# A change to a kernel

A Trainium2 kernel in raw Bass. Each change is traced through the code before it is run; then its result is given, and at the end why.

## The inputs

The reference program's inputs, by name, type and shape:

~~~text
L0_attn_x: float32 [8, 256, 128]
L0_attn_in_w: float32 [256, 128]
L0_attn_in_b: float32 [256]
L0_attn_conv_w: float32 [256, 1, 4]
L0_attn_conv_b: float32 [256]
L0_attn_xp_w: float32 [32, 256]
L0_attn_xp_b: float32 [32]
L0_attn_out_w: float32 [128, 16]
L0_attn_out_b: float32 [128]
L0_ffn_w1_w: float32 [512, 128]
L0_ffn_w1_s: float32 [512]
L0_ffn_w2_w: float32 [512, 128]
L0_ffn_w2_s: float32 [512]
L0_ffn_h1_w: float32 [512, 512]
L0_ffn_h1_s: float32 [512]
L0_ffn_h2_w: float32 [512, 512]
L0_ffn_h2_s: float32 [512]
L0_ffn_w3_w: float32 [128, 512]
L0_ffn_w3_s: float32 [128]
L1_attn_wq: float32 [128, 1024]
L1_attn_wk: float32 [128, 1024]
L1_attn_wv: float32 [128, 1024]
L1_attn_wo: float32 [1024, 128]
L1_attn_W1: float32 [16, 64, 64]
L1_attn_b1: float32 [16, 1, 64]
L1_attn_theta: float32 [16, 64, 1]
L1_attn_theta_bias: float32 [16, 1, 1]
L1_attn_alpha: float32 [64]
L1_attn_gamma: float32 [16, 1, 64]
L1_attn_beta: float32 [16, 1, 64]
L1_ffn_gate_w: float32 [8, 128]
L1_ffn_gate_b: float32 [8]
L1_ffn_w1: float32 [8, 128, 512]
L1_ffn_b1: float32 [8, 512]
L1_ffn_w2: float32 [8, 512, 128]
L1_ffn_b2: float32 [8, 128]
L1_ffn_sw1: float32 [128, 512]
L1_ffn_sb1: float32 [512]
L1_ffn_sw2: float32 [512, 128]
L1_ffn_sb2: float32 [128]
~~~

## The kernel

This version passes the check below. Parts that the changes do not touch are left out, as marked.

~~~python
from contextlib import ExitStack
import concourse.bass as bass
from concourse import mybir
F32 = mybir.dt.float32
I32 = mybir.dt.int32
U32 = mybir.dt.uint32
ALU = mybir.AluOpType
ACT = mybir.ActivationFunctionType
AX_X = mybir.AxisListType.X
P = 128
BATCH, SEQ, D = 8, 256, 128
TOK = BATCH * SEQ
NB = 512
NBLK = TOK // NB
BPB = NB // SEQ
HID = 512
KC = HID // P
DI, NST, TAPS = 256, 16, 4
DC = DI // P
PAD = TAPS - 1
NH, HD, CH = 16, 64, 64
NCH = SEQ // CH
NQ = NH // 2
QD = NQ * HD
EXP = 8
NE = EXP + 1
LN_EPS, TTT_EPS, TOPK_EPS = 1e-5, 1e-6, 1e-6
COLS = {}
_at = 0
for _name, _n in (("in_b", DC), ("conv_w", DC * TAPS), ("conv_b", DC), ("w1_s", KC), ("w2_s", KC),
# ... lines 31 to 35 left out
NCOLS = _at
M_CENTER, M_MEAN, M_NEG, M_VAR, M_IDENT = range(5)
class Signal:
    def __init__(self, sem, per):
        self.sem, self.per = sem, per
    def at(self, i, k):
        return i * self.per + (k + self.per)
    def before(self, i, k):
        return i * self.per + k
def build(nc, a, out):
    with ExitStack() as ctx:
        def sb(name, shape, dt=F32):
            return ctx.enter_context(nc.sbuf_tensor(name, shape, dt))
        def sem(name):
            return ctx.enter_context(nc.semaphore(name))
        credited = []
        def signal(name, per):
            s = Signal(sem(name), per)
            credited.append(s)
            return s
        x_sb = sb("x_sb", [P, TOK])
        xn = sb("xn", [P, TOK])
        mats = sb("mats", [P, 5 * P])
        cols = sb("cols", [P, NCOLS])
        eps_ln = sb("eps_ln", [P, 2])
        def mat(n):
            return mats[:, n * P:(n + 1) * P]
        def col(name, k=0, n=1, rows=P):
            return cols[0:rows, COLS[name][0] + k:COLS[name][0] + k + n]
        in_w = sb("in_w", [P, DI])
        l0 = sb("l0", [P, 2 * KC * HID + 2 * HID + KC * D])
        h1 = l0[:, 0:KC * HID].rearrange("p (k n) -> p k n", k=KC)
        h2 = l0[:, KC * HID:2 * KC * HID].rearrange("p (k n) -> p k n", k=KC)
        w1, w2 = (l0[:, 2 * KC * HID + n * HID:2 * KC * HID + (n + 1) * HID] for n in range(2))
        w3 = l0[:, 2 * KC * HID + 2 * HID:].rearrange("p (k n) -> p k n", k=KC)
        xp_w = sb("xp_w", [P, DC, 96])
        xp_row = sb("xp_row", [1, 96 + NB])
        out_w = sb("out_w", [NST, D])
        wq = sb("wq", [P, NH * HD])
        wk = sb("wk", [P, NH * HD])
        wt = sb("wt", [P, NH * HD])
        wo = sb("wo", [P, NQ, D])
        mw1 = sb("mw1", [P, NE, HID])
        mw2 = sb("mw2", [P, NE * KC, D])
        mb2 = sb("mb2", [EXP, D])
        gate_w = sb("gate_w", [P, EXP])
        wqo = sb("wqo", [P, D])
        w_th = sb("w_th", [P, NH])
        be_wo = sb("be_wo", [P, 1])
        w_init = sb("w_init", [P, QD])
        e_init = sb("e_init", [P, NH * HD])
        gg = sb("gg", [P, NH * HD])
        gb = sb("gb", [P, NH * HD])
        work = sb("work", [P, 12288])
        used = [0]
        def cut(n):
            used[0] += n
            assert used[0] <= 12288
            return work[:, used[0] - n:used[0]]
# ... lines 95 to 100 left out
        ssm = cut(5 * NB).rearrange("p (c n) -> p c n", c=5)
# ... lines 102 to 107 left out
        hid = cut(2 * KC * NB).rearrange("p (e f n) -> p e f n", e=2, f=KC)
        xb = sb("xb", [P, NB])
        combT = sb("combT", [EXP, NB])
        comb_bc = sb("comb_bc", [P, EXP, NB])
        xh, gx, eg, esum, ktok = (l0[:, n * NH * HD:(n + 1) * NH * HD] for n in range(5))
        wqT, wkT = comb_bc[:, 0:2], comb_bc[:, 2:4]
        sq2 = sb("sq2", [P, NH * HD])
        ttok = sb("ttok", [P, 2, NH * HD])
        sq = sb("sq", [P, NH * HD])
        wst = sb("wst", [P, BPB, QD])
        macc = sb("macc", [P, NB])
        mtmp = sb("mtmp", [P, NB])
        osb = l0[:, 5 * NH * HD:5 * NH * HD + NB]
        small = sb("small", [P, 400])
        pstat = small[:, 0:16]
        idx = sb("idx", [P, 4, 8], U32)
        ps = ctx.enter_context(nc.psum_tensor("ps", [P, 8 * NB], F32))
        def bank(n, rows=P, a0=0):
            return ps[a0:a0 + rows, n * NB:(n + 1) * NB]
        comb_dram = nc.dram_tensor("comb_dram", (EXP, NB), F32, kind="Internal").ap()
        ld_x, ld_small, ld_a, ld_b, ld_c = (sem(n) for n in ("ld_x", "ld_small", "ld_a", "ld_b", "ld_c"))
        ld_m = sem("ld_m")
        PREP = 12
        CLOADS = 12 * 16
        eps_set, pads_set = sem("eps_set"), sem("pads_set")
        stand, stand_dve = sem("stand"), sem("stand_dve")
        ln_centred, ln_sq, ln_var, ln_sd, ln_rs = (
            sem(n) for n in ("ln_centred", "ln_sq", "ln_var", "ln_sd", "ln_rs"))
        ln_out = signal("ln_out", 1)
# ... lines 137 to 151 left out
        a_o = signal("a_o", 1)
        a_w3 = signal("a_w3", 1)
        a_res = signal("a_res", 2)
        a_step = sem("a_step")
        p_dve, p_pe, p_pool = sem("p_dve"), sem("p_pe"), sem("p_pool")
        b_xb = signal("b_xb", 1)
        b_gate = signal("b_gate", 1)
        b_gz = signal("b_gz", 2)
        b_th = signal("b_th", 2)
        b_comb = signal("b_comb", 1)
        b_ct = signal("b_ct", 1)
        b_ctc = signal("b_ctc", 1)
        b_cst = signal("b_cst", 16)
        b_cbc = signal("b_cbc", 16)
        NRING = 2 * NQ + 6 * NCH + NE * KC
        r_pe = signal("r_pe", NRING)
        RA = 2 * NQ + 4 * NCH + NE * KC
# ... lines 169 to 190 left out
        m_mul = signal("m_mul", NE)
        m_add = signal("m_add", NE - 1)
        t_out = signal("t_out", 1)
        t_res = signal("t_res", 2)
        t_dma = signal("t_dma", 16)
        b_step = sem("b_step")
        BSTEPS = 12 + 17 * NCH
        RING0 = 4
        ring = [("k", q, r_act) for q in range(NQ)]
        def ring_pair(kind, c, who):
            return [(kind, (c, p), who) for p in range(2)]
        def ring_up(e):
            return [("up", (e, f), r_act) for f in range(KC)]
# ... lines 204 to 220 left out
        assert sum(r[2] is r_act for r in ring) == RA
        def ring_bank(kind, which):
            return RING0 + ring_no[(kind, which)] % 3
        def by_parity(t, p):
            return t[:, :].rearrange("p (q h d) -> p h q d", h=2, d=HD)[:, p]
        def by_batch(t):
            return t.rearrange("p (b c k) -> p b c k", b=BPB, c=NCH)
        def by_chunk(t):
            return t.rearrange("p (c b k) -> p b c k", b=BPB, c=NCH)
        def over_d(t):
            return t.unsqueeze(2).to_broadcast([P, NQ, HD])
        def qd(t):
            return t.rearrange("p (q d) -> p q d", q=NQ)
        def blk(i):
            return bass.ds(i * NB, NB)
        block = ctx.enter_context(nc.Block())
        @block.sync
        def _(sp):
            for s in credited:
                sp.sem_inc(s.sem, s.per)
            sp.dma_start(mats[:, :], a["mats"]).then_inc(ld_x, 16)
            sp.dma_start(x_sb[:, :], a["xT"]).then_inc(ld_x, 16)
            sp.dma_start(cols[:, :], a["cols"]).then_inc(ld_small, 16)
            sp.dma_start(in_w[:, :], a["in_w"]).then_inc(ld_a, 16)
            sp.dma_start(w1[:, :], a["w1"]).then_inc(ld_a, 16)
            sp.dma_start(w2[:, :], a["w2"]).then_inc(ld_a, 16)
            sp.dma_start(xp_w[:, :, :], a["xp_w"]).then_inc(ld_a, 16)
            sp.dma_start(xp_row[:, :], a["xp_row"]).then_inc(ld_a, 16)
            sp.dma_start(out_w[:, :], a["out_w"]).then_inc(ld_a, 16)
            sp.dma_start(h1[:, :, :], a["h1"]).then_inc(ld_b, 16)
            sp.dma_start(h2[:, :, :], a["h2"]).then_inc(ld_b, 16)
            sp.dma_start(w3[:, :, :], a["w3"]).then_inc(ld_b, 16)
            for dst, name in ((wq, "wq"), (wk, "wk"), (wt, "wv"), (mb2, "mb2"), (gate_w, "gate_w"),
                              (w_init, "w_init")):
                sp.dma_start(dst[:, :], a[name]).then_inc(ld_c, 16)
            sp.dma_start(e_init[:, :], a["e_init"]).then_inc(ld_c, 16)
            sp.dma_start(wo[:, :, :], a["wo"]).then_inc(ld_c, 16)
            sp.dma_start(gg[:, :], a["gamma_row"].partition_broadcast(P)).then_inc(ld_c, 16)
            sp.dma_start(gb[:, :], a["beta_row"].partition_broadcast(P)).then_inc(ld_c, 16)
            sp.dma_start(comb_bc[:, 0:2, :], a["wqT"]).then_inc(ld_c, 16)
            sp.dma_start(comb_bc[:, 2:4, :], a["wkT"]).then_inc(ld_c, 16)
            sp.dma_start(mw1[:, :, :], a["mw1"]).then_inc(ld_m, 16)
            sp.dma_start(mw2[:, :, :], a["mw2"]).then_inc(ld_m, 16)
            with sp.Fori(0, NBLK) as i:
                sp.wait_ge(b_ctc.sem, b_ctc.at(i, 1))
                sp.wait_ge(b_cbc.sem, b_cbc.before(i, 16))
                sp.dma_start(comb_dram, combT[:, :]).then_inc(b_cst.sem, 16)
                sp.wait_ge(b_cst.sem, b_cst.at(i, 16))
                sp.wait_ge(m_mul.sem, m_mul.before(i, NE))
                sp.dma_start(comb_bc[:, :, :], comb_dram.partition_broadcast(P)).then_inc(b_cbc.sem, 16)
                sp.wait_ge(t_res.sem, t_res.at(i, 2))
                sp.dma_start(out[:, bass.ds(i * NB, NB)], osb[:, :]).then_inc(t_dma.sem, 16)
            sp.wait_ge(t_dma.sem, t_dma.at(NBLK - 1, 16))
        @block.gpsimd
        def _(pool):
            pool.memset(eps_ln[:, 0:1], LN_EPS).then_inc(eps_set, 1)
            pool.memset(eps_ln[:, 1:2], TTT_EPS).then_inc(eps_set, 1)
            pool.memset(hpad[:, :, :, 0:PAD], 0.0).then_inc(pads_set, 1)
            pool.memset(small[:, 384:400], -0.5).then_inc(eps_set, 1)
            pool.wait_ge(eps_set, 3)
            pool.wait_ge(ld_c, CLOADS)
            pool.tensor_tensor(wt[:, :], wk[:, :], wt[:, :], ALU.subtract).then_inc(p_pool, 1)
            pool.tensor_tensor(gb[:, :], gg[:, :], gb[:, :], ALU.mult).then_inc(p_pool, 1)
            pool.wait_ge(p_pool, 2)
            pool.tensor_tensor(wt[:, :], wt[:, :], gg[:, :], ALU.mult).then_inc(p_pool, 1)
            pool.wait_ge(p_pool, 3)
            pool.tensor_tensor(gg[:, :], gg[:, :], gg[:, :], ALU.mult).then_inc(p_pool, 1)
            pool.wait_ge(p_pool, 4)
            with pool.Fori(0, NBLK) as i:
                def query_deviations(c):
                    pool.wait_ge(q_ve.sem, q_ve.at(i, c + 1))
                    pool.tensor_tensor(small[:, 240:256], small[:, 224:240], small[:, 384:400],
                                       ALU.pow).then_inc(q_r.sem, 1)
                for c in range(NCH):
                    pool.wait_ge(z_ve.sem, z_ve.at(i, c + 1))
                    pool.wait_ge(w_dve.sem, w_dve.before(i, 2 * c + 2) if c == 0 else w_dve.at(i, 2 * c))
                    pool.tensor_tensor(small[:, 16:32], small[:, 0:16], small[:, 384:400],
                                       ALU.pow).then_inc(z_r.sem, 1)
                    h = slice(0, QD)
                    pool.wait_ge(z_xh.sem, z_xh.at(i, 2 * c + 1))
                    pool.tensor_tensor(qd(gx[:, h]), qd(xh[:, h]), by_parity(gg, 0),
                                       ALU.mult).then_inc(z_gm.sem, 1)
                    pool.wait_ge(z_gm.sem, z_gm.at(i, c + 1))
                    pool.wait_ge(r_dve.sem, r_dve.at(i, taken_no[("t", (c, 0))]))
                    pool.tensor_tensor(gx[:, h], gx[:, h], ttok[:, c % 2, h], ALU.add).then_inc(z_gx.sem, 1)
                    if c:
                        query_deviations(c - 1)
                    pool.wait_ge(z_s2.sem, z_s2.at(i, c + 1))
                    pool.tensor_tensor(qd(sq[:, h]), qd(xh[:, h]), over_d(small[:, 48:56]),
                                       ALU.mult).then_inc(z_u.sem, 1)
                    if c:
                        pool.wait_ge(q_pe.sem, q_pe.at(i, 2 * c))
                    for p in range(2):
                        pool.wait_ge(z_eg.sem, z_eg.at(i, 2 * c + 1 + p))
                        pool.tensor_tensor(by_parity(esum, 1 - p), by_parity(e_init if c == 0 else esum, 1 - p),
                                           by_parity(eg, 1 - p), ALU.add).then_inc(z_es.sem, 1)
                query_deviations(NCH - 1)
        @block.tensor
        def _(pe):
            def layernorm(turn):
                base = turn * NBLK
                with pe.Fori(0, NBLK) as i:
                    pe.matmul(ps[:, bass.ds(i * 2 * NB, NB)], mat(M_CENTER), x_sb[:, blk(i)],
                              start=True, stop=True).then_inc(ln_centred, 1)
                with pe.Fori(0, NBLK) as i:
                    pe.wait_ge(ln_sq, i + base + 1)
                    pe.matmul(ps[:, bass.ds(i * 2 * NB + NB, NB)], mat(M_MEAN), lsq[:, bass.ds(i * 2 * NB, NB)],
                              start=True, stop=True).then_inc(ln_var, 1)
            pe.wait_ge(ld_x, 32)
            layernorm(0)
            pe.wait_ge(ln_out.sem, ln_out.at(NBLK - 1, 1))
            pe.wait_ge(ld_a, 6 * 16)
            with pe.Fori(0, NBLK) as i:
                for m in range(DC):
                    pe.wait_ge(a_g2.sem, a_g2.before(i, 2 + m + 1))
                    pe.matmul(bank(m), in_w[:, m * P:(m + 1) * P], xn[:, blk(i)],
                              start=True, stop=True).then_inc(a_in.sem, 1)
                for m in range(KC):
                    b = (2 + 2 * m) % 8
                    if m == 0:
                        pe.wait_ge(a_res.sem, a_res.before(i, 2))
                    if m == 1:
                        pe.wait_ge(a_g2.sem, a_g2.before(i, 2))
                    if m == 3:
                        pe.wait_ge(a_pad.sem, a_pad.at(i, DC))
                    pe.matmul(bank(b), w1[:, m * P:(m + 1) * P], xn[:, blk(i)], start=True, stop=True)
                    pe.matmul(bank(b + 1), w2[:, m * P:(m + 1) * P], xn[:, blk(i)],
                              start=True, stop=True).then_inc(a_w12.sem, 1)
                pe.wait_ge(ld_b, 3 * 16)
                pe.wait_ge(a_u.sem, a_u.at(i, 2))
                for k in range(KC):
                    pe.wait_ge(a_u.sem, a_u.at(i, k + 1))
                    for m in range(KC):
                        mm = pe.matmul(bank(2 + m), h1[:, k, m * P:(m + 1) * P], u0[:, k],
                                       start=(k == 0), stop=(k == KC - 1), skip_group_check=True)
                        if k == KC - 1:
                            mm.then_inc(a_h1.sem, 1)
                for k in range(KC):
                    pe.wait_ge(a_g1.sem, a_g1.at(i, k + 1))
                    for m in range(KC):
                        mm = pe.matmul(bank((6 + m) % 8), h2[:, k, m * P:(m + 1) * P], g1[:, k],
                                       start=(k == 0), stop=(k == KC - 1), skip_group_check=True)
                        if k == KC - 1:
                            mm.then_inc(a_h2.sem, 1)
                pe.wait_ge(a_hs.sem, a_hs.at(i, DC))
                for k in range(DC):
                    pe.matmul(bank(3, 96), xp_w[:, k], hs[:, k], start=(k == 0), stop=False)
                pe.matmul(bank(3, 96), xp_row[:, 0:96], xp_row[:, 96:96 + NB], start=False,
                          stop=True).then_inc(a_xp.sem, 1)
                for k in range(KC):
                    pe.wait_ge(a_g2.sem, a_g2.at(i, k + 1))
                    mm = pe.matmul(bank(2), w3[:, k], g2[:, k], start=(k == 0), stop=(k == KC - 1))
                mm.then_inc(a_w3.sem, 1)
                pe.wait_ge(a_y.sem, a_y.at(i, BPB))
                pe.matmul(bank(4), out_w[:, :], ssm[0:NST, 4], start=True, stop=True).then_inc(a_o.sem, 1)
            pe.wait_ge(ld_c, CLOADS)
            for q in range(NQ):
                pe.matmul(bank(6)[:, 0:P], wqT[:, q // 4, (q % 4) * P:(q % 4 + 1) * P], wo[:, q],
                          start=(q == 0), stop=(q == NQ - 1))
            for q in range(NQ):
                pe.matmul(bank(7)[:, 0:1], wo[:, q], col("beta", q), start=(q == 0), stop=(q == NQ - 1))
            for q in range(NQ):
                mm = pe.matmul(bank(7)[:, NH:2 * NH].rearrange("p (h q) -> p q h", h=2)[:, q],
                               wkT[:, q // 4, (q % 4) * P:(q % 4 + 1) * P], col("theta", 2 * q, 2),
                               start=True, stop=True)
            mm.then_inc(p_pe, 1)
            pe.wait_ge(a_res.sem, a_res.at(NBLK - 1, 2))
            pe.wait_ge(p_dve, 3)
            layernorm(1)
            pe.wait_ge(ln_out.sem, ln_out.at(2 * NBLK - 1, 1))
            pe.wait_ge(p_dve, PREP)
            pe.wait_ge(p_pool, 4)
            pe.wait_ge(ld_m, 2 * 16)
            with pe.Fori(0, NBLK) as i:
                def free(kind, which):
                    n = ring_no[(kind, which)] - 3
                    if n < 0:
                        n = max(m for m in range(-3, 0) if (m + NRING) % 3 == (n + 3) % 3)
                    k, w, s = ring[n]
                    pe.wait_ge(s.sem, (s.before if n < 0 else s.at)(i, taken_no[(k, w)]))
                    return bank(ring_bank(kind, which))
                def tokens(c):
                    return xb[:, c * P:(c + 1) * P]
                def project_targets(c):
                    for p in range(2):
                        pe.matmul(free("t", (c, p)), tokens(c), by_parity(wt, p), start=True,
                                  stop=True).then_inc(r_pe.sem, 1)
                def turn(kind, c, pair):
                    for s in range(2):
                        to = free(kind, (c, s))
                        for n in range(4):
                            mm = pe.transpose(to[:, n * P:(n + 1) * P], pair(4 * s + n), mat(M_IDENT))
                        mm.then_inc(r_pe.sem, 1)
                def turn_queries(c):
                    pe.wait_ge(q_n.sem, q_n.at(i, 2 * c + 2))
                    turn("v", c, lambda q: sq2[:, q * P:(q + 1) * P])
                def up(e):
                    for f in range(KC):
                        pe.matmul(free("up", (e, f)), mw1[:, e, f * P:(f + 1) * P], xn[:, blk(i)],
                                  start=True, stop=True).then_inc(r_pe.sem, 1)
                def down(e):
                    pe.wait_ge(m_mul.sem, m_mul.at(i, e) if e else m_mul.before(i, NE))
                    for f in range(KC):
                        pe.wait_ge(r_act.sem, r_act.at(i, taken_no[("up", (e, f))]))
                        mm = pe.matmul(bank(7), mw2[:, e * KC + f], hid[:, e % 2, f], start=(f == 0),
                                       stop=(f == KC - 1))
                    mm.then_inc(m_pe.sem, 1)
                def through(to, sums, x, w, c, done):
                    for p in range(2):
                        pe.matmul(bank(to + p), mat(M_NEG), by_parity(sums, p), start=True, stop=False,
                                  skip_group_check=True)
                        for q in range(NQ):
                            for b in range(BPB):
                                r = slice(64 * p, 64 * p + 64)
                                at = (to + p) * NB + q * HD
                                fr = c * P + b * CH
                                mm = pe.matmul(ps[64 * b:64 * b + 64, at:at + HD], x[r, q, fr:fr + CH],
                                               w(r, b, q), start=False, stop=True, skip_group_check=True)
                        mm.then_inc(done.sem, 1)
                pe.wait_ge(b_xb.sem, b_xb.at(i, 1))
                pe.wait_ge(t_res.sem, t_res.before(i, 2))
                for j in range(NB // P):
                    pe.matmul(ps[:, j * EXP:(j + 1) * EXP], xb[:, j * P:(j + 1) * P], gate_w[:, :],
                              start=True, stop=True)
                for c in range(NCH):
                    mm = pe.matmul(ps[:, 64 + c * NH:64 + (c + 1) * NH], tokens(c), w_th[:, :],
                                   start=True, stop=True)
                mm.then_inc(b_gate.sem, 1)
                for q in range(NQ):
                    pe.matmul(free("k", q), wk[:, q * P:(q + 1) * P], xb[:, :], start=True,
                              stop=True).then_inc(r_pe.sem, 1)
                pe.wait_ge(b_comb.sem, b_comb.at(i, 1))
                for j in range(NB // P):
                    mm = pe.transpose(ps[0:EXP, NB + j * P:NB + (j + 1) * P],
                                      small[:, 96 + 8 * j:104 + 8 * j], mat(M_IDENT))
                mm.then_inc(b_ct.sem, 1)
                project_targets(0)
                pe.wait_ge(b_gz.sem, b_gz.at(i, 2))
                pe.wait_ge(b_ctc.sem, b_ctc.at(i, 1))
                def keys_through(c):
                    if c:
                        pe.wait_ge(z_es.sem, z_es.at(i, 2 * c))
                        pe.wait_ge(w_dve.sem, w_dve.at(i, 2 * c))
                        through(0, esum, xkT, lambda r, b, q: wst[r, b, q * HD:(q + 1) * HD], c, z_pe)
                    else:
                        pe.wait_ge(r_act.sem, r_act.at(i, taken_no[("k", NQ - 1)]))
                        through(0, e_init, xkT, lambda r, b, q: w_init[r, q * HD:(q + 1) * HD], c, z_pe)
                def queries_through(c):
                    pe.wait_ge(w_dve.sem, w_dve.at(i, 2 * c + 2))
                    pe.wait_ge(z_es.sem, z_es.at(i, 2 * c + 2))
                    if c == 0:
                        pe.wait_ge(r_act.sem, r_act.at(i, taken_no[("q", NQ - 1)]))
                    through(2, esum, xqT, lambda r, b, q: wst[r, b, q * HD:(q + 1) * HD], c, q_pe)
                keys_through(0)
                for q in range(NQ):
                    pe.matmul(free("q", q), wq[:, q * P:(q + 1) * P], xb[:, :], start=True,
                              stop=True).then_inc(r_pe.sem, 1)
                for c in range(NCH):
                    turn("kt", c, lambda q: xkT[:, q, c * P:(c + 1) * P])
                    if c + 1 < NCH:
# ... lines 481 to 489 left out
                    for b in range(BPB):
                        for q in range(NQ):
                            for p in range(2):
                                r = slice(64 * b, 64 * b + 64)
                                nat = slice((2 * q + p) * HD, (2 * q + p + 1) * HD)
                                mm = pe.matmul(ps[64 * p:64 * p + 64, (2 + b) * NB + q * HD:(2 + b) * NB + (q + 1) * HD],
                                               ktok[r, nat], eg[r, nat], start=True, stop=True,
                                               skip_group_check=True)
                        mm.then_inc(w_pe.sem, 1)
                    down(2 * c + 1)
                    if c + 1 < NCH:
# ... lines 501 to 513 left out
            def layernorm(turn):
                base = turn * NBLK
                with act.Fori(0, NBLK) as i:
                    act.wait_ge(ln_centred, i + base + 1)
                    act.activation(lsq[:, bass.ds(i * 2 * NB, NB)], ps[:, bass.ds(i * 2 * NB, NB)],
                                   ACT.Square).then_inc(ln_sq, 1)
                with act.Fori(0, NBLK) as i:
                    act.wait_ge(ln_var, i + base + 1)
                    act.activation(lsq[:, bass.ds(i * 2 * NB + NB, NB)], ps[:, bass.ds(i * 2 * NB + NB, NB)],
                                   ACT.Sqrt, bias=eps_ln[:, 0:1]).then_inc(ln_sd, 1)
# ... lines 524 to 559 left out
                def take(kind, which):
                    act.wait_ge(r_pe.sem, r_pe.at(i, ring_no[(kind, which)] + 1))
                    return bank(ring_bank(kind, which))
                def keys_by_token(c):
                    for p in range(2):
                        src = take("kt", (c, p))
                        act.wait_ge(w_pe.sem, w_pe.at(i, 2 * c) if c else w_pe.before(i, 2 * NCH))
                        act.activation(ktok[:, p * QD:(p + 1) * QD], src, ACT.Copy).then_inc(r_act.sem, 1)
                def queries_turned(c):
                    for s in range(2):
                        act.activation(xqT[:, 4 * s:4 * s + 4, c * P:(c + 1) * P],
                                       take("v", (c, s)).rearrange("p (q t) -> p q t", q=4),
                                       ACT.Copy).then_inc(r_act.sem, 1)
                def query_squares(c):
                    for p in range(2):
                        act.wait_ge(q_pe.sem, q_pe.at(i, 2 * c + p + 1))
                        act.activation(sq2[:, p * QD:(p + 1) * QD], bank(2 + p), ACT.Square)\
                            .then_inc(q_sq.sem, 1)
                def gelus(e):
                    act.wait_ge(m_pe.sem, m_pe.at(i, e - 1) if e >= 2 else m_pe.before(i, NE))
                    for f in range(KC):
                        act.activation(hid[:, e % 2, f], take("up", (e, f)), ACT.Gelu,
                                       bias=col("b1", e * KC + f)).then_inc(r_act.sem, 1)
# ... lines 583 to 611 left out
        def _(dve):
            tt, ts, stt = dve.tensor_tensor, dve.tensor_scalar, dve.scalar_tensor_tensor
            def layernorm(turn):
                base = turn * NBLK
                with dve.Fori(0, NBLK) as i:
                    dve.wait_ge(ln_sd, i + base + 1)
                    dev = lsq[:, bass.ds(i * 2 * NB + NB, NB)]
                    dve.reciprocal(dev, dev).then_inc(ln_rs, 1)
                with dve.Fori(0, NBLK) as i:
                    dve.wait_ge(ln_rs, i + base + 1)
                    dev = lsq[:, bass.ds(i * 2 * NB + NB, NB)]
                    o = by_chunk(xn[:, blk(i)]) if turn else xn[:, blk(i)]
                    centred = ps[:, bass.ds(i * 2 * NB, NB)]
                    tt(o, by_batch(centred) if turn else centred, by_batch(dev) if turn else dev, ALU.mult)\
                        .then_inc(ln_out.sem, 1)
# ... lines 627 to 661 left out
            def step(ins):
                done[0] += 1
                ins.then_inc(p_dve, 1)
                dve.wait_ge(p_dve, done[0])
            dve.wait_ge(ld_c, CLOADS)
            dve.wait_ge(p_pe, 1)
            step(dve.tensor_copy(wqo[:, :], bank(6)[:, 0:P]))
# ... lines 669 to 684 left out
            assert done[0] == PREP
            layernorm(1)
            dve.wait_ge(ln_out.sem, ln_out.at(2 * NBLK - 1, 1))
            dve.wait_ge(p_pool, 4)
            with dve.Fori(0, NBLK) as i:
                n_steps = [0]
                def link(ins):
                    n_steps[0] += 1
                    ins.then_inc(b_step, 1)
                    dve.wait_ge(b_step, i * BSTEPS + n_steps[0])
                def link_later(ins):
                    n_steps[0] += 1
                    return ins.then_inc(b_step, 1) and n_steps[0]
                def after(n):
                    dve.wait_ge(b_step, i * BSTEPS + n)
                def take(kind, which):
                    dve.wait_ge(r_pe.sem, r_pe.at(i, ring_no[(kind, which)] + 1))
                    return bank(ring_bank(kind, which))
                def targets(c):
                    for p in range(2):
                        src = take("t", (c, p))
                        tt(qd(ttok[:, c % 2, p * QD:(p + 1) * QD]), qd(src), by_parity(gb, p),
                           ALU.add).then_inc(r_dve.sem, 1)
                def query_variances(c):
                    v2 = small[:, 224:240]
                    for p in range(2):
                        dve.wait_ge(q_sq.sem, q_sq.at(i, 2 * c + p + 1))
                        ins = dve.tensor_reduce(v2[:, 8 * p:8 * p + 8], qd(sq2[:, p * QD:(p + 1) * QD]), AX_X, ALU.add)
                    link(ins)
                    ts(v2, v2, 1.0 / HD, TTT_EPS, ALU.mult, ALU.add).then_inc(q_ve.sem, 1)
                def normalise_queries(c):
                    dve.wait_ge(q_r.sem, q_r.at(i, c + 1))
                    for p in range(2):
                        tt(by_parity(sq2, p), qd(bank(2 + p)), over_d(small[:, 240 + 8 * p:248 + 8 * p]),
                           ALU.mult).then_inc(q_n.sem, 1)
                def mix(e):
                    dve.wait_ge(m_pe.sem, m_pe.at(i, e + 1))
                    if e == 0:
                        dve.wait_ge(b_cbc.sem, b_cbc.at(i, 16))
                        dve.wait_ge(t_res.sem, t_res.before(i, 2))
                        tt(macc[:, :], bank(7), comb_bc[:, 0], ALU.mult).then_inc(m_mul.sem, 1)
                        return
                    if e >= 2:
                        dve.wait_ge(m_add.sem, m_add.at(i, e - 1))
                    if e < EXP:
                        tt(mtmp[:, :], bank(7), comb_bc[:, e], ALU.mult).then_inc(m_mul.sem, 1)
                    else:
                        ts(mtmp[:, :], bank(7), col("sb2"), 0.1, ALU.add, ALU.mult).then_inc(m_mul.sem, 1)
                    dve.wait_ge(m_mul.sem, m_mul.at(i, e + 1))
                    tt(macc[:, :], macc[:, :], mtmp[:, :], ALU.add).then_inc(m_add.sem, 1)
                dve.tensor_copy(xb[:, :], xn[:, blk(i)]).then_inc(b_xb.sem, 1)
                dve.wait_ge(b_gate.sem, b_gate.at(i, 1))
                tt(small[:, 224:256].rearrange("p (j e) -> p j e", e=EXP),
                   ps[:, 0:32].rearrange("p (j e) -> p j e", e=EXP),
                   col("gate_b", 0, EXP).unsqueeze(1).to_broadcast([P, 4, EXP]), ALU.add).then_inc(b_gz.sem, 1)
                tt(small[:, 256:320].rearrange("p (c h) -> p c h", h=NH),
                   ps[:, 64:128].rearrange("p (c h) -> p c h", h=NH),
                   col("theta_bias", 0, NH).unsqueeze(1).to_broadcast([P, NCH, NH]), ALU.add).then_inc(b_gz.sem, 1)
                dve.wait_ge(b_th.sem, b_th.at(i, 2))
                score = small[:, 320:352]
# ... lines 745 to 849 left out
def kernel(**v):
# ... lines 851 to 854 left out
    def A(n):
        return v["L0_attn_" + n]
    def M(n):
        return v["L0_ffn_" + n]
    def T(n):
        return v["L1_attn_" + n]
    def E(n):
        return v["L1_ffn_" + n]
    f = np.float32
    def chunks(w, n):
        return w.reshape(n, P, -1).transpose(1, 0, 2)
# ... lines 866 to 870 left out
    packed = {
# ... lines 872 to 879 left out
        "alpha": np.tile(T("alpha"), 2).reshape(P, 1),
        "inv_index": np.tile(f(1) / np.arange(1, CH + 1, dtype=f), 2).reshape(P, 1),
# ... lines 882 to 887 left out
        at, n = COLS[name]
# ... lines 889 to 893 left out
    xp_w = np.zeros((P, DC, 96), f)
    xw = A("xp_w").T.reshape(DC, P, 2 * NST).transpose(1, 0, 2)
    xp_w[:, :, 0:16], xp_w[:, :, 32:48], xp_w[:, :, 64:80] = xw[:, :, 0:16], xw[:, :, 16:32], 1
    xp_row = np.zeros((1, 96 + NB), f)
    xp_row[0, 0:16], xp_row[0, 32:48], xp_row[0, 96:] = A("xp_b")[0:16], A("xp_b")[16:32], 1
    e_init = np.zeros((P, NH * HD), f)
    e_init[0] = e_init[64] = T("b1").reshape(NH * HD)
    arrays = {
        "xT": A("x").reshape(TOK, D).T, "mats": mats, "cols": cols,
        "in_w": A("in_w").T, "w1": M("w1_w").T, "w2": M("w2_w").T,
        "h1": chunks(M("h1_w").T, KC), "h2": chunks(M("h2_w").T, KC), "w3": chunks(M("w3_w").T, KC),
        "xp_w": xp_w, "xp_row": xp_row, "out_w": A("out_w").T,
        "wq": T("wq"), "wk": T("wk"), "wv": T("wv"), "wo": chunks(T("wo"), NQ),
        "wqT": chunks(T("wq").T, NQ).reshape(P, 2, NB), "wkT": chunks(T("wk").T, NQ).reshape(P, 2, NB),
        "gamma_row": T("gamma").reshape(NH * HD), "beta_row": T("beta").reshape(NH * HD),
        "w_init": T("W1").reshape(NQ, P, HD).transpose(1, 0, 2).reshape(P, QD),
        "e_init": e_init,
# ... lines 911 to 916 left out
    for name, x in arrays.items():
        x = np.ascontiguousarray(x)
        fed["in_" + name] = x
        aps[name] = nc.dram_tensor("in_" + name, x.shape, mybir.dt.from_np(x.dtype), kind="ExternalInput").ap()
    out = nc.dram_tensor("out", (D, TOK), F32, kind="ExternalOutput").ap()
# ... lines 922 to 925 left out
~~~

## The check

Each version is built for the chip and then run in the instruction-level simulator with its race detector on. The run must end, and the outputs must be finite and agree with the reference within bounds. A version can fail by a data race, a semaphore race, a deadlock, NaN or inf, wrong values, a read of memory that it has not written, or a refusal by the build. The simulator fills memory that was never written with NaN and refuses most reads of bytes that still belong to an earlier tile.

## Change 1, to the kernel above

~~~diff
--- before.py
+++ after.py
@@ -2,7 +2,7 @@
 import concourse.bass as bass
 from concourse import mybir
 F32 = mybir.dt.float32
-I32 = mybir.dt.int32
+F32R = mybir.dt.float32r
 U32 = mybir.dt.uint32
 ALU = mybir.AluOpType
 ACT = mybir.ActivationFunctionType
@@ -24,6 +24,8 @@
 QD = NQ * HD
 EXP = 8
 NE = EXP + 1
+NSPLIT = 1
+MIXES = 2
 LN_EPS, TTT_EPS, TOPK_EPS = 1e-5, 1e-6, 1e-6
 COLS = {}
 _at = 0
@@ -57,31 +59,27 @@
         xn = sb("xn", [P, TOK])
         mats = sb("mats", [P, 5 * P])
         cols = sb("cols", [P, NCOLS])
-        eps_ln = sb("eps_ln", [P, 2])
         def mat(n):
             return mats[:, n * P:(n + 1) * P]
         def col(name, k=0, n=1, rows=P):
             return cols[0:rows, COLS[name][0] + k:COLS[name][0] + k + n]
-        in_w = sb("in_w", [P, DI])
         l0 = sb("l0", [P, 2 * KC * HID + 2 * HID + KC * D])
         h1 = l0[:, 0:KC * HID].rearrange("p (k n) -> p k n", k=KC)
         h2 = l0[:, KC * HID:2 * KC * HID].rearrange("p (k n) -> p k n", k=KC)
         w1, w2 = (l0[:, 2 * KC * HID + n * HID:2 * KC * HID + (n + 1) * HID] for n in range(2))
         w3 = l0[:, 2 * KC * HID + 2 * HID:].rearrange("p (k n) -> p k n", k=KC)
-        xp_w = sb("xp_w", [P, DC, 96])
-        xp_row = sb("xp_row", [1, 96 + NB])
-        out_w = sb("out_w", [NST, D])
-        wq = sb("wq", [P, NH * HD])
-        wk = sb("wk", [P, NH * HD])
-        wt = sb("wt", [P, NH * HD])
+        wq = sb("wq", [P, 2, NH * HD], F32R)
+        wk = sb("wk", [P, 2, NH * HD], F32R)
+        wt = sb("wt", [P, 2, NH * HD], F32R)
+        mw1_s = sb("mw1_s", [P, 2, NSPLIT, HID], F32R)
+        xb_s = sb("xb_s", [P, 2, NB], F32R)
         wo = sb("wo", [P, NQ, D])
-        mw1 = sb("mw1", [P, NE, HID])
+        mw1 = sb("mw1", [P, NE - NSPLIT, HID])
         mw2 = sb("mw2", [P, NE * KC, D])
         mb2 = sb("mb2", [EXP, D])
         gate_w = sb("gate_w", [P, EXP])
         wqo = sb("wqo", [P, D])
         w_th = sb("w_th", [P, NH])
-        be_wo = sb("be_wo", [P, 1])
         w_init = sb("w_init", [P, QD])
         e_init = sb("e_init", [P, NH * HD])
         gg = sb("gg", [P, NH * HD])
@@ -108,9 +106,8 @@
         hid = cut(2 * KC * NB).rearrange("p (e f n) -> p e f n", e=2, f=KC)
         xb = sb("xb", [P, NB])
         combT = sb("combT", [EXP, NB])
-        comb_bc = sb("comb_bc", [P, EXP, NB])
+        comb_bc = sb("comb_bc", [P, MIXES, NB])
         xh, gx, eg, esum, ktok = (l0[:, n * NH * HD:(n + 1) * NH * HD] for n in range(5))
-        wqT, wkT = comb_bc[:, 0:2], comb_bc[:, 2:4]
         sq2 = sb("sq2", [P, NH * HD])
         ttok = sb("ttok", [P, 2, NH * HD])
         sq = sb("sq", [P, NH * HD])
@@ -119,18 +116,31 @@
         mtmp = sb("mtmp", [P, NB])
         osb = l0[:, 5 * NH * HD:5 * NH * HD + NB]
         small = sb("small", [P, 400])
+        in_w = xb[:, 0:DI]
+        xp_w = xb[:, DI:DI + DC * 96].rearrange("p (k n) -> p k n", k=DC)
+        xp_b = mtmp[0:1, 0:96]
+        ones = macc[0:1, :]
+        out_w = mtmp[0:NST, P:P + D]
         pstat = small[:, 0:16]
+        be_wo = small[:, 381:382]
+        eps_ln = small[:, 379:381]
+        wqT = ttok[:, 0].rearrange("p (q n) -> p q n", q=NQ)
+        wkT = ttok[:, 1].rearrange("p (q n) -> p q n", q=NQ)
+        wk_f, wq_f, wv_f = sq2[:, :], sq[:, :], wst[:, :, :].rearrange("p b n -> p (b n)")
+        mw1_f = [comb_bc[:, n] for n in range(MIXES)]
+        mw1_f += [t[:, n * HID:(n + 1) * HID] for t in (wk_f, wq_f, wv_f) for n in range(2)]
         idx = sb("idx", [P, 4, 8], U32)
         ps = ctx.enter_context(nc.psum_tensor("ps", [P, 8 * NB], F32))
         def bank(n, rows=P, a0=0):
             return ps[a0:a0 + rows, n * NB:(n + 1) * NB]
         comb_dram = nc.dram_tensor("comb_dram", (EXP, NB), F32, kind="Internal").ap()
         ld_x, ld_small, ld_a, ld_b, ld_c = (sem(n) for n in ("ld_x", "ld_small", "ld_a", "ld_b", "ld_c"))
-        ld_m = sem("ld_m")
+        ld_m, ld_s = sem("ld_m"), sem("ld_s")
+        P_FREE, P_POOL = 9, 10 + 2 * NSPLIT
         PREP = 12
         CLOADS = 12 * 16
         eps_set, pads_set = sem("eps_set"), sem("pads_set")
-        stand, stand_dve = sem("stand"), sem("stand_dve")
+        stand, stand_dve, stand_sp = sem("stand"), sem("stand_dve"), sem("stand_sp")
         ln_centred, ln_sq, ln_var, ln_sd, ln_rs = (
             sem(n) for n in ("ln_centred", "ln_sq", "ln_var", "ln_sd", "ln_rs"))
         ln_out = signal("ln_out", 1)
@@ -154,7 +164,7 @@
         a_res = signal("a_res", 2)
         a_step = sem("a_step")
         p_dve, p_pe, p_pool = sem("p_dve"), sem("p_pe"), sem("p_pool")
-        b_xb = signal("b_xb", 1)
+        b_xb = signal("b_xb", 3)
         b_gate = signal("b_gate", 1)
         b_gz = signal("b_gz", 2)
         b_th = signal("b_th", 2)
@@ -162,7 +172,7 @@
         b_ct = signal("b_ct", 1)
         b_ctc = signal("b_ctc", 1)
         b_cst = signal("b_cst", 16)
-        b_cbc = signal("b_cbc", 16)
+        b_cbc = signal("b_cbc", 16 * EXP)
         NRING = 2 * NQ + 6 * NCH + NE * KC
         r_pe = signal("r_pe", NRING)
         RA = 2 * NQ + 4 * NCH + NE * KC
@@ -241,34 +251,46 @@
             sp.dma_start(mats[:, :], a["mats"]).then_inc(ld_x, 16)
             sp.dma_start(x_sb[:, :], a["xT"]).then_inc(ld_x, 16)
             sp.dma_start(cols[:, :], a["cols"]).then_inc(ld_small, 16)
-            sp.dma_start(in_w[:, :], a["in_w"]).then_inc(ld_a, 16)
+            sp.dma_start(in_w, a["in_w"]).then_inc(ld_a, 16)
             sp.dma_start(w1[:, :], a["w1"]).then_inc(ld_a, 16)
             sp.dma_start(w2[:, :], a["w2"]).then_inc(ld_a, 16)
             sp.dma_start(xp_w[:, :, :], a["xp_w"]).then_inc(ld_a, 16)
-            sp.dma_start(xp_row[:, :], a["xp_row"]).then_inc(ld_a, 16)
-            sp.dma_start(out_w[:, :], a["out_w"]).then_inc(ld_a, 16)
+            sp.dma_start(xp_b, a["xp_b"]).then_inc(ld_a, 16)
+            sp.dma_start(ones, a["ones"]).then_inc(ld_a, 16)
+            sp.dma_start(out_w, a["out_w"]).then_inc(ld_a, 16)
             sp.dma_start(h1[:, :, :], a["h1"]).then_inc(ld_b, 16)
             sp.dma_start(h2[:, :, :], a["h2"]).then_inc(ld_b, 16)
             sp.dma_start(w3[:, :, :], a["w3"]).then_inc(ld_b, 16)
-            for dst, name in ((wq, "wq"), (wk, "wk"), (wt, "wv"), (mb2, "mb2"), (gate_w, "gate_w"),
-                              (w_init, "w_init")):
-                sp.dma_start(dst[:, :], a[name]).then_inc(ld_c, 16)
+            for dst, name in ((wq_f, "wq"), (wk_f, "wk"), (wv_f, "wv"), (mb2[:, :], "mb2"),
+                              (gate_w[:, :], "gate_w"), (w_init[:, :], "w_init")):
+                sp.dma_start(dst, a[name]).then_inc(ld_c, 16)
             sp.dma_start(e_init[:, :], a["e_init"]).then_inc(ld_c, 16)
             sp.dma_start(wo[:, :, :], a["wo"]).then_inc(ld_c, 16)
             sp.dma_start(gg[:, :], a["gamma_row"].partition_broadcast(P)).then_inc(ld_c, 16)
             sp.dma_start(gb[:, :], a["beta_row"].partition_broadcast(P)).then_inc(ld_c, 16)
-            sp.dma_start(comb_bc[:, 0:2, :], a["wqT"]).then_inc(ld_c, 16)
-            sp.dma_start(comb_bc[:, 2:4, :], a["wkT"]).then_inc(ld_c, 16)
-            sp.dma_start(mw1[:, :, :], a["mw1"]).then_inc(ld_m, 16)
+            sp.dma_start(ttok[:, 0], a["wqT"]).then_inc(ld_c, 16)
+            sp.dma_start(ttok[:, 1], a["wkT"]).then_inc(ld_c, 16)
+            if NSPLIT < NE:
+                sp.dma_start(mw1[:, :, :], a["mw1"][:, NSPLIT:, :]).then_inc(ld_m, 16)
             sp.dma_start(mw2[:, :, :], a["mw2"]).then_inc(ld_m, 16)
+            sp.wait_ge(p_pool, P_FREE)
+            for e in range(NSPLIT):
+                sp.dma_start(mw1_f[e], a["mw1"][:, e, :]).then_inc(ld_s, 16)
             with sp.Fori(0, NBLK) as i:
-                sp.wait_ge(b_ctc.sem, b_ctc.at(i, 1))
-                sp.wait_ge(b_cbc.sem, b_cbc.before(i, 16))
+                def wait(signal, value):
+                    sp.wait_ge(signal.sem, value)
+                    sp.sem_inc(stand_sp, 1)
+                wait(b_ctc, b_ctc.at(i, 1))
+                wait(b_cbc, b_cbc.before(i, 16 * EXP))
                 sp.dma_start(comb_dram, combT[:, :]).then_inc(b_cst.sem, 16)
-                sp.wait_ge(b_cst.sem, b_cst.at(i, 16))
-                sp.wait_ge(m_mul.sem, m_mul.before(i, NE))
-                sp.dma_start(comb_bc[:, :, :], comb_dram.partition_broadcast(P)).then_inc(b_cbc.sem, 16)
-                sp.wait_ge(t_res.sem, t_res.at(i, 2))
+                wait(b_cst, b_cst.at(i, 16))
+                for e in range(EXP):
+                    wait(m_mul, m_mul.before(i, NE) if e < MIXES else m_mul.at(i, e - MIXES + 1))
+                    if e:
+                        wait(b_cbc, b_cbc.at(i, 16 * e))
+                    sp.dma_start(comb_bc[:, e % MIXES, :],
+                                 comb_dram[e].partition_broadcast(P)).then_inc(b_cbc.sem, 16)
+                wait(t_res, t_res.at(i, 2))
                 sp.dma_start(out[:, bass.ds(i * NB, NB)], osb[:, :]).then_inc(t_dma.sem, 16)
             sp.wait_ge(t_dma.sem, t_dma.at(NBLK - 1, 16))
         @block.gpsimd
@@ -279,13 +301,26 @@
             pool.memset(small[:, 384:400], -0.5).then_inc(eps_set, 1)
             pool.wait_ge(eps_set, 3)
             pool.wait_ge(ld_c, CLOADS)
-            pool.tensor_tensor(wt[:, :], wk[:, :], wt[:, :], ALU.subtract).then_inc(p_pool, 1)
-            pool.tensor_tensor(gb[:, :], gg[:, :], gb[:, :], ALU.mult).then_inc(p_pool, 1)
-            pool.wait_ge(p_pool, 2)
-            pool.tensor_tensor(wt[:, :], wt[:, :], gg[:, :], ALU.mult).then_inc(p_pool, 1)
-            pool.wait_ge(p_pool, 3)
-            pool.tensor_tensor(gg[:, :], gg[:, :], gg[:, :], ALU.mult).then_inc(p_pool, 1)
-            pool.wait_ge(p_pool, 4)
+            done = [0]
+            def step(ins):
+                done[0] += 1
+                ins.then_inc(p_pool, 1)
+                pool.wait_ge(p_pool, done[0])
+            def split(to, src):
+                step(pool.tensor_copy(to[:, 0], src))
+                step(pool.tensor_tensor(to[:, 1], src, to[:, 0], ALU.subtract))
+            split(wq, wq_f)
+            split(wk, wk_f)
+            step(pool.tensor_tensor(wv_f, wk_f, wv_f, ALU.subtract))
+            step(pool.tensor_tensor(gb[:, :], gg[:, :], gb[:, :], ALU.mult))
+            step(pool.tensor_tensor(wk_f, wv_f, gg[:, :], ALU.mult))
+            split(wt, wk_f)
+            step(pool.tensor_tensor(gg[:, :], gg[:, :], gg[:, :], ALU.mult))
+            for e in range(NSPLIT):
+                if e == 0:
+                    pool.wait_ge(ld_s, 16 * NSPLIT)
+                split(mw1_s[:, :, e], mw1_f[e])
+            assert done[0] == P_POOL
             with pool.Fori(0, NBLK) as i:
                 def query_deviations(c):
                     pool.wait_ge(q_ve.sem, q_ve.at(i, c + 1))
@@ -329,7 +364,7 @@
             pe.wait_ge(ld_x, 32)
             layernorm(0)
             pe.wait_ge(ln_out.sem, ln_out.at(NBLK - 1, 1))
-            pe.wait_ge(ld_a, 6 * 16)
+            pe.wait_ge(ld_a, 7 * 16)
             with pe.Fori(0, NBLK) as i:
                 for m in range(DC):
                     pe.wait_ge(a_g2.sem, a_g2.before(i, 2 + m + 1))
@@ -365,23 +400,23 @@
                 pe.wait_ge(a_hs.sem, a_hs.at(i, DC))
                 for k in range(DC):
                     pe.matmul(bank(3, 96), xp_w[:, k], hs[:, k], start=(k == 0), stop=False)
-                pe.matmul(bank(3, 96), xp_row[:, 0:96], xp_row[:, 96:96 + NB], start=False,
+                pe.matmul(bank(3, 96), xp_b, ones, start=False,
                           stop=True).then_inc(a_xp.sem, 1)
                 for k in range(KC):
                     pe.wait_ge(a_g2.sem, a_g2.at(i, k + 1))
                     mm = pe.matmul(bank(2), w3[:, k], g2[:, k], start=(k == 0), stop=(k == KC - 1))
                 mm.then_inc(a_w3.sem, 1)
                 pe.wait_ge(a_y.sem, a_y.at(i, BPB))
-                pe.matmul(bank(4), out_w[:, :], ssm[0:NST, 4], start=True, stop=True).then_inc(a_o.sem, 1)
+                pe.matmul(bank(4), out_w, ssm[0:NST, 4], start=True, stop=True).then_inc(a_o.sem, 1)
             pe.wait_ge(ld_c, CLOADS)
             for q in range(NQ):
-                pe.matmul(bank(6)[:, 0:P], wqT[:, q // 4, (q % 4) * P:(q % 4 + 1) * P], wo[:, q],
+                pe.matmul(bank(6)[:, 0:P], wqT[:, q], wo[:, q],
                           start=(q == 0), stop=(q == NQ - 1))
             for q in range(NQ):
                 pe.matmul(bank(7)[:, 0:1], wo[:, q], col("beta", q), start=(q == 0), stop=(q == NQ - 1))
             for q in range(NQ):
                 mm = pe.matmul(bank(7)[:, NH:2 * NH].rearrange("p (h q) -> p q h", h=2)[:, q],
-                               wkT[:, q // 4, (q % 4) * P:(q % 4 + 1) * P], col("theta", 2 * q, 2),
+                               wkT[:, q], col("theta", 2 * q, 2),
                                start=True, stop=True)
             mm.then_inc(p_pe, 1)
             pe.wait_ge(a_res.sem, a_res.at(NBLK - 1, 2))
@@ -389,7 +424,7 @@
             layernorm(1)
             pe.wait_ge(ln_out.sem, ln_out.at(2 * NBLK - 1, 1))
             pe.wait_ge(p_dve, PREP)
-            pe.wait_ge(p_pool, 4)
+            pe.wait_ge(p_pool, P_POOL)
             pe.wait_ge(ld_m, 2 * 16)
             with pe.Fori(0, NBLK) as i:
                 def free(kind, which):
@@ -401,10 +436,14 @@
                     return bank(ring_bank(kind, which))
                 def tokens(c):
                     return xb[:, c * P:(c + 1) * P]
+                def product(to, left, right):
+                    for n, (l, r) in enumerate(((0, 0), (1, 0), (0, 1))):
+                        mm = pe.matmul(to, left(l), right(r), start=(n == 0), stop=(n == 2))
+                    return mm
                 def project_targets(c):
                     for p in range(2):
-                        pe.matmul(free("t", (c, p)), tokens(c), by_parity(wt, p), start=True,
-                                  stop=True).then_inc(r_pe.sem, 1)
+                        product(free("t", (c, p)), lambda s: xb_s[:, s, c * P:(c + 1) * P],
+                                lambda s: by_parity(wt[:, s], p)).then_inc(r_pe.sem, 1)
                 def turn(kind, c, pair):
                     for s in range(2):
                         to = free(kind, (c, s))
@@ -416,8 +455,13 @@
                     turn("v", c, lambda q: sq2[:, q * P:(q + 1) * P])
                 def up(e):
                     for f in range(KC):
-                        pe.matmul(free("up", (e, f)), mw1[:, e, f * P:(f + 1) * P], xn[:, blk(i)],
-                                  start=True, stop=True).then_inc(r_pe.sem, 1)
+                        to = free("up", (e, f))
+                        if e < NSPLIT:
+                            mm = product(to, lambda s: mw1_s[:, s, e, f * P:(f + 1) * P], lambda s: xb_s[:, s])
+                        else:
+                            mm = pe.matmul(to, mw1[:, e - NSPLIT, f * P:(f + 1) * P], xb[:, :],
+                                           start=True, stop=True)
+                        mm.then_inc(r_pe.sem, 1)
                 def down(e):
                     pe.wait_ge(m_mul.sem, m_mul.at(i, e) if e else m_mul.before(i, NE))
                     for f in range(KC):
@@ -446,9 +490,10 @@
                     mm = pe.matmul(ps[:, 64 + c * NH:64 + (c + 1) * NH], tokens(c), w_th[:, :],
                                    start=True, stop=True)
                 mm.then_inc(b_gate.sem, 1)
+                pe.wait_ge(b_xb.sem, b_xb.at(i, 3))
                 for q in range(NQ):
-                    pe.matmul(free("k", q), wk[:, q * P:(q + 1) * P], xb[:, :], start=True,
-                              stop=True).then_inc(r_pe.sem, 1)
+                    product(free("k", q), lambda s: wk[:, s, q * P:(q + 1) * P],
+                            lambda s: xb_s[:, s]).then_inc(r_pe.sem, 1)
                 pe.wait_ge(b_comb.sem, b_comb.at(i, 1))
                 for j in range(NB // P):
                     mm = pe.transpose(ps[0:EXP, NB + j * P:NB + (j + 1) * P],
@@ -473,8 +518,8 @@
                     through(2, esum, xqT, lambda r, b, q: wst[r, b, q * HD:(q + 1) * HD], c, q_pe)
                 keys_through(0)
                 for q in range(NQ):
-                    pe.matmul(free("q", q), wq[:, q * P:(q + 1) * P], xb[:, :], start=True,
-                              stop=True).then_inc(r_pe.sem, 1)
+                    product(free("q", q), lambda s: wq[:, s, q * P:(q + 1) * P],
+                            lambda s: xb_s[:, s]).then_inc(r_pe.sem, 1)
                 for c in range(NCH):
                     turn("kt", c, lambda q: xkT[:, q, c * P:(c + 1) * P])
                     if c + 1 < NCH:
@@ -685,7 +730,7 @@
             assert done[0] == PREP
             layernorm(1)
             dve.wait_ge(ln_out.sem, ln_out.at(2 * NBLK - 1, 1))
-            dve.wait_ge(p_pool, 4)
+            dve.wait_ge(p_pool, P_POOL)
             with dve.Fori(0, NBLK) as i:
                 n_steps = [0]
                 def link(ins):
@@ -719,20 +764,24 @@
                            ALU.mult).then_inc(q_n.sem, 1)
                 def mix(e):
                     dve.wait_ge(m_pe.sem, m_pe.at(i, e + 1))
+                    if e < EXP:
+                        dve.wait_ge(b_cbc.sem, b_cbc.at(i, 16 * (e + 1)))
                     if e == 0:
-                        dve.wait_ge(b_cbc.sem, b_cbc.at(i, 16))
                         dve.wait_ge(t_res.sem, t_res.before(i, 2))
                         tt(macc[:, :], bank(7), comb_bc[:, 0], ALU.mult).then_inc(m_mul.sem, 1)
                         return
                     if e >= 2:
                         dve.wait_ge(m_add.sem, m_add.at(i, e - 1))
                     if e < EXP:
-                        tt(mtmp[:, :], bank(7), comb_bc[:, e], ALU.mult).then_inc(m_mul.sem, 1)
+                        tt(mtmp[:, :], bank(7), comb_bc[:, e % MIXES], ALU.mult).then_inc(m_mul.sem, 1)
                     else:
                         ts(mtmp[:, :], bank(7), col("sb2"), 0.1, ALU.add, ALU.mult).then_inc(m_mul.sem, 1)
                     dve.wait_ge(m_mul.sem, m_mul.at(i, e + 1))
                     tt(macc[:, :], macc[:, :], mtmp[:, :], ALU.add).then_inc(m_add.sem, 1)
                 dve.tensor_copy(xb[:, :], xn[:, blk(i)]).then_inc(b_xb.sem, 1)
+                dve.tensor_copy(xb_s[:, 0], xn[:, blk(i)]).then_inc(b_xb.sem, 1)
+                dve.wait_ge(b_xb.sem, b_xb.at(i, 2))
+                tt(xb_s[:, 1], xb[:, :], xb_s[:, 0], ALU.subtract).then_inc(b_xb.sem, 1)
                 dve.wait_ge(b_gate.sem, b_gate.at(i, 1))
                 tt(small[:, 224:256].rearrange("p (j e) -> p j e", e=EXP),
                    ps[:, 0:32].rearrange("p (j e) -> p j e", e=EXP),
@@ -894,17 +943,17 @@
     xp_w = np.zeros((P, DC, 96), f)
     xw = A("xp_w").T.reshape(DC, P, 2 * NST).transpose(1, 0, 2)
     xp_w[:, :, 0:16], xp_w[:, :, 32:48], xp_w[:, :, 64:80] = xw[:, :, 0:16], xw[:, :, 16:32], 1
-    xp_row = np.zeros((1, 96 + NB), f)
-    xp_row[0, 0:16], xp_row[0, 32:48], xp_row[0, 96:] = A("xp_b")[0:16], A("xp_b")[16:32], 1
+    xp_b = np.zeros((1, 96), f)
+    xp_b[0, 0:16], xp_b[0, 32:48] = A("xp_b")[0:16], A("xp_b")[16:32]
     e_init = np.zeros((P, NH * HD), f)
     e_init[0] = e_init[64] = T("b1").reshape(NH * HD)
     arrays = {
         "xT": A("x").reshape(TOK, D).T, "mats": mats, "cols": cols,
         "in_w": A("in_w").T, "w1": M("w1_w").T, "w2": M("w2_w").T,
         "h1": chunks(M("h1_w").T, KC), "h2": chunks(M("h2_w").T, KC), "w3": chunks(M("w3_w").T, KC),
-        "xp_w": xp_w, "xp_row": xp_row, "out_w": A("out_w").T,
+        "xp_w": xp_w, "xp_b": xp_b, "ones": np.ones((1, NB), f), "out_w": A("out_w").T,
         "wq": T("wq"), "wk": T("wk"), "wv": T("wv"), "wo": chunks(T("wo"), NQ),
-        "wqT": chunks(T("wq").T, NQ).reshape(P, 2, NB), "wkT": chunks(T("wk").T, NQ).reshape(P, 2, NB),
+        "wqT": chunks(T("wq").T, NQ).reshape(P, NH * HD), "wkT": chunks(T("wk").T, NQ).reshape(P, NH * HD),
         "gamma_row": T("gamma").reshape(NH * HD), "beta_row": T("beta").reshape(NH * HD),
         "w_init": T("W1").reshape(NQ, P, HD).transpose(1, 0, 2).reshape(P, QD),
         "e_init": e_init,
~~~

### Trace

1. Inventory of the diff.
- Constants: `I32` goes and `F32R` comes; `NSPLIT = 1`, `MIXES = 2`.
- Tensors removed: `in_w`, `xp_w`, `xp_row`, `out_w`, `eps_ln`, `be_wo`. They become views of `xb`, `mtmp`, `macc` and `small`.
- `wq`, `wk`, `wt` become [P, 2, 1024] F32R. `mw1_s` and `xb_s` are new. `mw1` loses one expert and `comb_bc` shrinks from 8 slots to 2.
- `wqT`/`wkT` view `ttok`; raw weights land in `sq`, `sq2`, `wst`.
- Semaphores: `ld_s`, `stand_sp`; `b_xb` per 3; `b_cbc` per 128; `P_FREE` 9, `P_POOL` 12.
- Sync: new loads, and eight broadcasts per block. Pool: splits. Tensor: `ld_a` 112, three-matmul products, `up` from `xb`. Vector: `xb_s` writes and per-expert `b_cbc` waits. Host: `xp_b`, `ones`, reshaped `wqT`/`wkT`.

2. Does it fit? Columns of 4 bytes: x_sb and xn 4096; mats 640; l0 5632; wq, wk, wt 6144; mw1_s 1024; xb_s 1024; wo 1024; mw1 8*512 = 4096; mw2 36*128 = 4608. Subtotal 28288.
Then mb2 128, gate_w 8, wqo 128, w_th 16, w_init 512, e_init, gg, gb 3072: 32152. work 12288: 44440. xb and combT 1024, comb_bc 1024, sq2 1024, ttok 2048, sq 1024, wst 1024, macc and mtmp 1024, small 400, idx 32: 53064 columns, or 212256 bytes.
The Trainium skill's SBUF page gives about 208 KiB usable, about 212,800 bytes. That leaves about 550 bytes, about 140 columns, for `cols`. Seen or implied entries: in_b 2, conv_w 8, conv_b 2, w1_s 4, w2_s 4, beta 8, theta 16, theta_bias 16, gate_b 8, b1 36, sb2, alpha, inv_index 3: 107. The rest of `COLS` is left out. About 30 columns remain for layer biases and the like. The sum is not closed, but nothing printed exceeds it.

3. Do the views fit their hosts? `in_w` takes 0:256 of `xb`, `xp_w` 256:448 of 512. `xp_b` takes 0:96 of `mtmp` row 0, `out_w` 128:256 of rows 0:16; disjoint. `ones` is `macc[0:1, :]`, 512 wide. `xp_b` and `ones` both start at partition 0, so the K=1 matmul has matching rows.

4. Are they loaded before use and overwritten only after? `ld_a` loads: in_w, w1, w2, xp_w, xp_b, ones, out_w = 7, and `pe.wait_ge(ld_a, 7 * 16)` agrees. The first printed overwriting of `xb` is in the layer 1 vector loop, after `dve.wait_ge(p_pe, 1)`; the matmul carrying `p_pe` follows every layer 0 matmul, and matmuls complete in program order. `macc` and `mtmp` are written after `m_pe`, later still. Whether left-out layer 0 code touches them is unseen.

5. `small` columns: `eps_ln` 379:381, `be_wo` 381:382, constants 384:400. Printed users stop at `score` 320:352. Could a left-out user reach 352:384? Lines 745 to 849 are left out, so that cannot be decided here; no printed line overlaps.

6. `wqT`, `wkT`: the host gives chunks of shape [P, 8, 128] reshaped to [P, 1024]; the view `(q n)` with q=8 gives n=128. `wqT[:, q]` equals the former `[q // 4, (q % 4) * P...]`. First overwriting of `ttok` is `targets`, in the loop after the `p_pe` wait. Ordered.

7. Pool count. split(wq) 1-2, split(wk) 3-4, subtract 5, gb 6, wk_f 7, split(wt) 8-9, gg 10, split(mw1) 11-12. `P_FREE` 9 and `P_POOL` 12 agree with `assert done[0] == P_POOL`. Each step waits for its predecessor, so the cross-core hazard does not arise. Step 7 overwrites `wk_f` after wk was split at 4 and the subtract at 5 read it. The value is (wk - wv) * gamma, as before, and gg is squared only after.
All Pool operands are SBUF.

8. Can Sync and Pool block each other? Sync waits `p_pool` 9; Pool needs only `ld_c` (12 loads: six in the tuple, e_init, wo, gg, gb, two ttok = 12), issued earlier. Then Sync loads `mw1_f[0] = comb_bc[:, 0]`, Pool waits `ld_s` 16, reads it, reaches 12. No cycle. `ld_m` gets mw1 and mw2, 32, as waited; `a["mw1"][:, 1:, :]` is [P, 8, 512], matching.

9. Does the first broadcast overwrite `comb_bc[:, 0]` too early? It waits `b_ctc.at(0, 1)`, which follows `b_ct` from Tensor, which has waited `p_pool` 12. Ordered.

10. Broadcast ring, i=0. Credits: b_cbc 128, m_mul 9. Sync waits b_cbc 128, stores combT, waits b_cst 32. e=0: m_mul 9, DMA to slot 0. e=1: m_mul 9, b_cbc at 144, slot 1. e=2: `m_mul.at(0, 1)` = 10, mix 0 done with slot 0. e=3: 11. e=7: 15, mix 5 done with slot 1. Vector mix(e) waits 128+16(e+1): mix 0 at 144, mix 7 at 256. At i=3, mix 7 waits 3*128+256 = 640. Only one broadcast is in flight on that semaphore, since each waits for the previous full count; the warning about two DMAs sharing a semaphore is met. Does mix 2 wait for a load needing mix 2? No, it needs mix 0. i=1: the store to comb_dram waits b_cbc 256, all eight reads landed. `before(1, 9)` = 18, all mixes. No deadlock.

11. `comb_dram[e].partition_broadcast(P)` is one row over 128 partitions, the form already used for `gamma_row`. Slot shape [P, 512] agrees.

12. `wait` adds `sp.sem_inc(stand_sp, 1)`, a counter nobody prints a wait on. It claims no completion, so nothing rests on it.

13. `b_xb` values, i=0: credit 3; copy xb 4, copy xb_s[0] 5, subtract 6. Tensor waits `at(0,1)` 4 before the gate, 6 before the keys. The subtract waits 5, covering both sources on the same engine. All increments come from one FIFO engine. i=3: 13, 14, 15.

14. Is `xb` or `xb_s` overwritten while Tensor still reads in the prior block? The last reads are `up(e)` and the projections. mix(8) waits `m_pe.at(i, 9)`, produced after all `up` matmuls of the block; the vector engine issues the next copies after it, if mix(8) ends the left-out part as its `m_add` chain implies. `up` using `xb` instead of `xn` reads the same bits.

15. Products: hi*hi, lo*hi, hi*lo, first with start, all on one whole bank, so no other group opens between them. Both operands are F32R each time, and the writers write F32R tiles, so rounding is done by the producer. The dropped lo*lo term is second order in the rounding. Gating stays in full fp32 from `xb`, so expert choice is unaffected. `by_parity(wt[:, s], p)` steps 128 and 1 along the free axis, 512 columns, legal for the moving side.
`mw1_s[:, s, e, ...]` for e=0, `mw1[:, e - 1, ...]` for 1 to 8: complete.

16. Raw weights in `sq`, `sq2`, `wst`: Pool's own `sq` writes come later in its queue; vector and tensor wait 12 before the loop; the scalar engine writes `sq2` only after `q_pe`. Any scratch use in left-out preparation is unseen.

17. Weighing: counts, shapes and waits agree everywhere printed. The riskiest access is the two-slot `comb_bc`, closed by `m_mul.at(i, e - MIXES + 1)` with `b_cbc.at(i, 16 * (e + 1))`. The remaining doubts are the narrow space (about 550 bytes for `cols`) and `small[:, 379:382]`, neither shown to fail. The forecast is a pass.

Verdict before the run: it passes the check (chance of passing: 80 in 100).

### Result

The version passed the check.

## Why change 1 passed

A near version failed with a semaphore race:

~~~text
SemaphoreRace: DVE (I-2623) waits for semaphore $147 b_cbc >= 144, which can be met by SP (I-161) (incremented it to 144) and also by SP (I-163) (incremented it to 160): on hardware the wait may pass after either.
~~~

From that version to this one:

~~~diff
--- before.py
+++ after.py
@@ -141,5 +141,5 @@
         CLOADS = 12 * 16
         eps_set, pads_set = sem("eps_set"), sem("pads_set")
-        stand, stand_dve = sem("stand"), sem("stand_dve")
+        stand, stand_dve, stand_sp = sem("stand"), sem("stand_dve"), sem("stand_sp")
         ln_centred, ln_sq, ln_var, ln_sd, ln_rs = (
             sem(n) for n in ("ln_centred", "ln_sq", "ln_var", "ln_sd", "ln_rs"))
@@ -278,13 +278,18 @@
                 sp.dma_start(mw1_f[e], a["mw1"][:, e, :]).then_inc(ld_s, 16)
             with sp.Fori(0, NBLK) as i:
-                sp.wait_ge(b_ctc.sem, b_ctc.at(i, 1))
-                sp.wait_ge(b_cbc.sem, b_cbc.before(i, 16 * EXP))
+                def wait(signal, value):
+                    sp.wait_ge(signal.sem, value)
+                    sp.sem_inc(stand_sp, 1)
+                wait(b_ctc, b_ctc.at(i, 1))
+                wait(b_cbc, b_cbc.before(i, 16 * EXP))
                 sp.dma_start(comb_dram, combT[:, :]).then_inc(b_cst.sem, 16)
-                sp.wait_ge(b_cst.sem, b_cst.at(i, 16))
+                wait(b_cst, b_cst.at(i, 16))
                 for e in range(EXP):
-                    sp.wait_ge(m_mul.sem, m_mul.before(i, NE) if e < MIXES else m_mul.at(i, e - MIXES + 1))
+                    wait(m_mul, m_mul.before(i, NE) if e < MIXES else m_mul.at(i, e - MIXES + 1))
+                    if e:
+                        wait(b_cbc, b_cbc.at(i, 16 * e))
                     sp.dma_start(comb_bc[:, e % MIXES, :],
                                  comb_dram[e].partition_broadcast(P)).then_inc(b_cbc.sem, 16)
-                sp.wait_ge(t_res.sem, t_res.at(i, 2))
+                wait(t_res, t_res.at(i, 2))
                 sp.dma_start(out[:, bass.ds(i * NB, NB)], osb[:, :]).then_inc(t_dma.sem, 16)
             sp.wait_ge(t_dma.sem, t_dma.at(NBLK - 1, 16))
~~~

Eight broadcasts per block now share `b_cbc`. `mix(0)` waits `b_cbc.at(0, 16)` = 0*128 + 16 + 128 = 144, meant as "slot 0 has landed".

In the near version e=0 and e=1 both waited only `m_mul.before(0, NE)` = 9, which the credit already meets. Both DMAs could be in flight together. The message shows this: the DVE wait for 144 could be met by SP (I-161), which raised the semaphore to 144, or by SP (I-163), which raised it to 160. With a credit of 128 and steps of 16, these are the e=0 and e=1 broadcasts of block 0.

The passing version adds `if e: wait(b_cbc, b_cbc.at(i, 16 * e))`. Broadcast 1 is issued only at 144, broadcast 2 at 160, and broadcast 7 at 240, so each threshold has one possible source.

The race rule comes from the message. The Trainium skill's DMA page gives the chip's reason: a DMA's increment of 16 is separate +1 writes from up to 16 engines, so two DMAs in flight can fill a count together before the first has landed.

The diff also adds `sp.sem_inc(stand_sp, 1)` after each wait in SP's block loop. No run separates its effect from the added wait, and no printed line waits on it.

The trace in hindsight. The forecast was right. Step 10 decided it: "each waits for the previous full count", with 144 before e=1, is the true protection.

Step 17 is false where it calls the ring "closed by `m_mul.at(i, e - MIXES + 1)` with `b_cbc.at(i, 16 * (e + 1))`". Both stood in the near version that raced; the closing line is SP's `b_cbc.at(i, 16 * e)`.

Step 13 is false in "All increments come from one FIFO engine": SP gives the credit of 3, and the vector engine gives 4, 5 and 6.

The pass settles, for the build and the simulator, the `cols` space in step 2, the `small` columns in step 5, and the unseen layer 0 and preparation users in steps 4 and 16. Step 14 rested partly on the left-out place of mix(8).

To carry over. When one DMA is split into several that count on one semaphore and a consumer waits for each piece's count, check that each next issue is ordered after the previous full count, or after the consumer's wait for that count. A consumer's per-piece thresholds and a slot-free wait on the piece two back do not give that.
